# A change to a kernel

A Trainium2 kernel in raw Bass. Each change is traced through the code before it is run; then its result is given, and at the end why.

## The kernel

This version passes the check below. Parts that the changes do not touch are left out, as marked.

~~~python
from contextlib import ExitStack
import concourse.bass as bass
from concourse import mybir
F32 = mybir.dt.float32
BF16 = mybir.dt.bfloat16
I32 = mybir.dt.int32
U32 = mybir.dt.uint32
ALU = mybir.AluOpType
ACT = mybir.ActivationFunctionType
AX = mybir.AxisListType
P = 128
BIG = 1e38
EPS = 1e-5
def build_gnn_moe(nc, x, src, dst, Wsrc, bsrc, Wdst, bdst, Wval, bval, attn,
                  gate_w, gate_b, w1, b1, w2, b2, gamma, beta, out):
    N, D = x.shape
    E = src.shape[0]
    H = attn.shape[1]
    FH = D // H
    NE, _, F = w1.shape
    KB = D // P
    FB = F // P
    NT = -(-N // P)
    LAST = N - (NT - 1) * P
    J = 4
    R = 4
    COLS = -(-E // (P * R * J)) * R * J
    GROUPS = COLS // J
    REC = D + 2 * H
    ACC = D + H
    M1 = J + 1
    TB = 7
    NBATCH = NT // TB
    S2 = 2 * NT
    WR = 3
    GR = 3
    MT = 2 * (-(-(2 * NT * P + NE * (P - 1)) // (2 * P)))
    assert NT == TB * NBATCH and (NT - 3) % 2 == 0 and GROUPS % R == 0 and D == 256 and F == 512
    with ExitStack() as ctx:
        def sb(name, shape, dt=F32):
            return ctx.enter_context(nc.sbuf_tensor(name, shape, dt))
        def sem(name):
            return ctx.enter_context(nc.semaphore(name))
        def dram(name, shape, dt=F32):
            return nc.dram_tensor(name, shape, dt, kind="Internal").ap()
        sv_table = dram("sv_table", [NT * P, 2 * D])
        d_table = dram("d_table", [NT * P, D])
        d_pairs = dram("d_pairs", [NT * P, 2 * D])
        records = dram("records", [COLS * P, REC])
        lane_tails = dram("lane_tails", [P + 1, REC])
        expert_in = dram("expert_in", [MT * P, D])
        expert_out = dram("expert_out", [MT * P, D])
        node_x = sb("node_x", [P, NT, D])
        node_h = sb("node_h", [P, NT, D])
        src_all = sb("src_all", [P, COLS + R * J], I32)
        dst_all = sb("dst_all", [P, COLS + R * J], I32)
        same = sb("same", [P, COLS + J])
        minus_low = sb("minus_low", [P, COLS])
        dst_high = sb("dst_high", [P, COLS], BF16)
        PK = 2 * (J - 1)
# ... lines 61 to 65 left out
        arena = sb("arena", [P, 18200])
        def part(at, *shape):
            n = 1
            for d in shape:
                n *= d
            v = arena[:, at:at + n]
            return v if len(shape) == 1 else v.rearrange("p (a b) -> p a b", a=shape[0])
# ... lines 73 to 75 left out
        def pick_diag(b, n):
            if n < J:
                return fd[b][:, 2 + n // 2, (n % 2) * P:(n % 2 + 1) * P]
            return more_diag[:, b % 2, n - J, :]
# ... lines 80 to 92 left out
        iota_p = sb("iota_p", [P, 1])
        iota_f = sb("iota_f", [P, P])
# ... lines 95 to 106 left out
        prev_dst = sb("prev_dst", [P, 1], I32)
        chain = sb("chain", [P, 1])
        nflag = sb("nflag", [P, 8, NT])
        idx_last = sb("idx_last", [P, NT], I32)
        idx_tail = sb("idx_tail", [P, NT], I32)
        top_w = sb("top_w", [P, 2, NT])
        slot = sb("slot", [P, S2], I32)
        tile_expert = sb("tile_expert", [P, MT], I32)
        b1_of = sb("b1_of", [P, FB, MT])
        epsc = sb("epsc", [P, 1])
        ZC = MT * D // (GROUPS // R - 1)
        assert ZC * (GROUPS // R - 1) == MT * D and ZC % (2 * R) == 0 and ZC // 2 <= 8 * NT
        zeros = nflag[:, :, :].rearrange("p k t -> p (k t)")[:, 0:ZC // 2]
        psum = ctx.enter_context(nc.psum_tensor("psum", [P, 8 * 512], F32))
# ... lines 121 to 125 left out
        sv0f, sv1f, fd0f, fd1f, thf, msgf, rec0f, rec1f = (
            part(at, n) for at, n in ((0, 3584), (3584, 3584), (7168, 1792), (8960, 1792), (10752, 1792),
                                      (12544, 1848), (14392, 1904), (16296, 1904)))
# ... lines 129 to 158 left out
        W = NE * S2
# ... lines 160 to 177 left out
        gamma_sb = rec1f[:, 784:784 + D]
        beta_sb = rec1f[:, 1040:1040 + D]
        share_t = fd1f[0:NE, 0:TB * P]
        b2_ps = psum[:, 1024:1024 + TB * D]
        w1_sb = [v[:, 0:KB * F].rearrange("p (k f) -> p k f", k=KB) for v in (sv0f, sv0f[:, KB * F:], part(7168, KB * F))]
        w2_sb = [v[:, 0:FB * D].rearrange("p (k f) -> p k f", k=FB) for v in (sv1f, sv1f[:, FB * D:], msgf)]
        tok = [sv0f[:, 2048 + 256 * b:2304 + 256 * b] for b in range(2)]
        tokT = [sv0f[:, 2560 + 256 * b:2816 + 256 * b].rearrange("p (k c) -> p k c", k=KB) for b in range(2)]
        hidT = [sv1f[:, 2048 + 512 * b:2560 + 512 * b].rearrange("p (k c) -> p k c", k=FB) for b in range(2)]
        eout = [thf[:, 256 * b:256 * b + 256] for b in range(2)]
        fdf = part(7168, 3584)
        got = [[(sv0f, sv1f, fdf)[b][:, 1792 * k:1792 * (k + 1)].rearrange("p (t d) -> p t d", t=TB)
                for k in range(2)] for b in range(GR)]
        sizes = (2, 5, 7, 7, 7, 7, 7, 5, 2)
        assert sum(sizes) == NT and max(sizes) <= TB
        last_batches = [(sum(sizes[:c]), sum(sizes[:c + 1])) for c in range(len(sizes))]
        def gathered_by(c):
            return 16 * 2 * sum(sizes[c % GR:c + 1:GR])
        block = ctx.enter_context(nc.Block())
        x_loaded = [sem(f"x_loaded{c}") for c in range(NBATCH)]
        x_padded = sem("x_padded")
        edges_padded = sem("edges_padded")
        edges_loaded = sem("edges_loaded")
        weights_loaded = sem("weights_loaded")
# ... lines 202 to 204 left out
        zeros_stored = sem("zeros_stored")
# ... lines 206 to 258 left out
        tile_sums_kept = sem("tile_sums_kept")
        ranks = sem("ranks")
        slot_ready = sem("slot_ready")
        e_hot_ready = sem("e_hot_ready")
        b1_turned = sem("b1_turned")
        routing_done = sem("routing_done")
        tokens_sent = [sem(f"tokens_sent{c}") for c in range(NBATCH)]
        tok_loaded = [sem(f"tok_loaded{b}") for b in range(2)]
        w1_loaded = [sem(f"w1_loaded{b}") for b in range(WR)]
        w2_loaded = [sem(f"w2_loaded{b}") for b in range(WR)]
        tok_turned = sem("tok_turned")
        tokT_ready = sem("tokT_ready")
        hidden = sem("hidden")
        hidT_ready = sem("hidT_ready")
        expert_done = sem("expert_done")
        eout_ready = sem("eout_ready")
        eout_stored = [sem(f"eout_stored{b}") for b in range(2)]
        out_gathered = [sem(f"out_gathered{b}") for b in range(GR)]
# ... lines 277 to 306 left out
        hot_used = sem("hot_used")
        def node_tiles(eng, head, tail=None):
            first, steps = 7, 6
            for t in range(first):
# ... lines 311 to 321 left out
        def first_pass():
            for c in range(NBATCH + 1):
                for part_of_norm, tiles in ((0, range(0, 2)), (1, range(2, 3)), (2, range(3, 5)), (3, range(5, 7))):
                    if c < NBATCH:
                        yield "norm", part_of_norm, c
                    if c:
                        for k in tiles:
                            yield "tile", None, (c - 1) * TB + k
        def expert_tiles(eng, step):
            first, steps, rest = 4, 6, 2
            def turns_of(i):
                return lambda n, off=0: ((i + off) % n, (i + off) // n)
            def turns_in(p, k):
                return lambda n, off=0: ((k + off) % n, p * (steps // n) + (k + off) // n)
            for i in range(first):
                step(i, turns_of(i), i, False)
            assert (MT - first - rest) % steps == 0
            with eng.Fori(0, (MT - first - rest) // steps) as p:
                for k in range(first, first + steps):
                    step(p * steps + k, turns_in(p, k), k, False)
            for i in range(MT - rest, MT):
                step(i, turns_of(i), i, i == MT - 1)
        def edge_groups(eng, head, tail=None):
            for g in range(R):
                head(g, g, g)
                if tail and g:
                    tail(g - 1, g - 1, g - 1)
            with eng.Fori(1, GROUPS // R) as i:
                for b in range(R):
                    head(i * R + b, b, R + b)
                    if tail:
                        tail(i * R + (b - 1) if b else (i - 1) * R + (R - 1), (b - 1) % R, R + b - 1)
            if tail:
                tail(GROUPS - 1, R - 1, GROUPS - 1)
        def by_nodes_a_group(eng, loop):
            eng.wait_ge(span_known, 1)
            few = eng.value_load(few_nodes[0:1, 0:1], min_val=0, max_val=1)
            with eng.If(few == 1):
                loop(True)
            with eng.Else():
                loop(False)
        @block.sync
        def _(sp):
            def load_x(c):
                full = min(TB, (N - c * TB * P) // P)
                sp.dma_start(node_x[:, c * TB:c * TB + full, :],
                             x[c * TB * P:(c * TB + full) * P, :].rearrange("(t p) d -> p t d", p=P)).then_inc(x_loaded[c], 16)
                if full < TB:
                    sp.wait_ge(x_padded, 1)
                    sp.dma_start(node_x[0:LAST, NT - 1, :], x[(NT - 1) * P:N, :]).then_inc(x_loaded[c], 16)
# ... lines 372 to 393 left out
            def store_tile(t, s, least):
                sp.wait_ge(stage_ready, t + 1)
                sp.dma_start(sv_table[bass.ds(t * P, P), :], stage[s][:, 0:2 * D]).then_inc(stage_stored[s], 16)
                sp.dma_start(d_table[bass.ds(t * P, P), :], stage[s][:, 2 * D:3 * D]).then_inc(stage_stored[s], 16)
                sp.dma_start(d_pairs[bass.ds(t * P, P), 0:D], stage[s][:, 2 * D:3 * D]).then_inc(stage_stored[s], 16)
                if least == 0:
                    sp.dma_start(d_pairs[0:P - 1, D:2 * D], stage[s][1:P, 2 * D:3 * D]).then_inc(stage_stored[s], 16)
                else:
                    sp.dma_start(d_pairs[bass.ds(t * P - 1, P), D:2 * D], stage[s][:, 2 * D:3 * D]).then_inc(stage_stored[s], 16)
            node_tiles(sp, store_tile)
            rv = records.rearrange("(p j) r -> p j r", p=P)
            zero_rows = expert_in.rearrange("(p r) d -> p (r d)", p=P)
            sp.wait_ge(zeros_made, 1)
            def store_group(g, b, least):
                sp.wait_ge(side_ready, g + 1)
                sp.wait_ge(rec_ready, g + 1)
                sp.dma_start(rv[:, bass.ds(g * J, J), :], rec[b % 2]).then_inc(rec_stored[b % 2], 16)
                if b == 0 and least >= R:
                    sp.dma_start(zero_rows[:, bass.ds((g - R) * (ZC // R), ZC)].rearrange("p (a z) -> p a z", a=2),
                                 zeros.unsqueeze(1).to_broadcast([P, 2, ZC // 2])).then_inc(zeros_stored, 16)
            edge_groups(sp, store_group)
            for b in range(2):
                sp.wait_ge(rec_stored[b], 16 * (GROUPS // 2))
            sp.wait_ge(tail_ready, 2)
            sp.dma_start(lane_tails[0:P, :], tail_sb).then_inc(tail_stored, 16)
            sp.dma_start(lane_tails[P:P + 1, :], no_tail).then_inc(tail_stored, 16)
            sp.dma_start(gate_w_sb, gate_w.rearrange("(k p) e -> p k e", p=P)).then_inc(gate_loaded, 16)
            sp.dma_start(gate_b_sb, gate_b.rearrange("(a e) -> a e", a=1).to_broadcast([P, NE])).then_inc(gate_loaded, 16)
            sp.wait_ge(x2_ready, NBATCH)
            sp.dma_start(gamma_sb, gamma.rearrange("(a e) -> a e", a=1).to_broadcast([P, D])).then_inc(ffn_loaded, 16)
            sp.dma_start(beta_sb, beta.rearrange("(a e) -> a e", a=1).to_broadcast([P, D])).then_inc(ffn_loaded, 16)
# ... lines 425 to 427 left out
            def load_weights(i, w, least):
                e = sp.value_load(tile_expert[0:1, bass.ds(i, 1)], min_val=0, max_val=NE - 1)
                def load_them():
                    if least >= WR:
                        sp.wait_ge(hidden, i - WR + 1)
                    sp.dma_start(w1_sb[w].unsqueeze(1), w1[bass.ds(e, 1), :, :].rearrange("a (k p) f -> p a k f", p=P)).then_inc(w1_loaded[w], 16)
                    if least >= WR:
                        sp.wait_ge(expert_done, i - WR + 1)
                    sp.dma_start(w2_sb[w].unsqueeze(1), w2[bass.ds(e, 1), :, :].rearrange("a (k p) f -> p a k f", p=P)).then_inc(w2_loaded[w], 16)
                if least < WR:
                    load_them()
                else:
                    before = sp.value_load(tile_expert[0:1, bass.ds(i - WR, 1)], min_val=0, max_val=NE - 1)
                    with sp.If(e != before):
                        load_them()
                    with sp.Else():
                        sp.wait_ge(hidden, i - WR + 1)
                        sp.sem_inc(w1_loaded[w], 16)
                        sp.wait_ge(expert_done, i - WR + 1)
                        sp.sem_inc(w2_loaded[w], 16)
            for i in range(WR):
                load_weights(i, i, 0)
            for c in range(NBATCH):
                sp.wait_ge(tokens_sent[c], 16 * 2 * TB)
            def load_tok(i, b, again):
                if again:
                    sp.wait_ge(tok_turned, i - 1)
                sp.dma_start(tok[b], expert_in[bass.ds(i * P, P), :]).then_inc(tok_loaded[b], 16)
            load_tok(0, 0, False)
            def load_expert(i, turns, least, last):
                if not last:
                    load_tok(i + 1, turns(2, 1)[0], least >= 1)
                if least >= WR:
                    load_weights(i, turns(WR)[0], least)
            expert_tiles(sp, load_expert)
            for c, (a, z) in enumerate(last_batches):
                sp.wait_ge(out_ready, c + 1)
                full = min(z, N // P) - a
                sp.dma_start(out[a * P:(a + full) * P, :].rearrange("(t p) d -> p t d", p=P),
                             got[c % GR][0][:, 0:full, :]).then_inc(out_stored[c % GR], 16)
                if z == NT:
                    sp.dma_start(out[(NT - 1) * P:N, :], got[c % GR][0][0:LAST, full, :]).then_inc(out_stored[c % GR], 16)
            for b in range(GR):
                stores = len(sizes[b::GR]) + ((len(sizes) - 1) % GR == b)
                sp.wait_ge(out_stored[b], 16 * stores)
        @block.gpsimd
        def _(pool):
# ... lines 475 to 506 left out
            def gather_edges(few):
                def gather_group(g, b, least):
                    pool.wait_ge(idx_ready, g + 1)
                    pool.sem_inc(gathers_issued, 1)
                    for j in range(J):
                        pool.indirect_dma_start(sv[b][:, j, :], None, sv_table,
                                                bass.IndirectOffsetOnAxis(idx_src[b][:, j:j + 1], 0)).then_inc(gathered[b], 16)
                    if few:
                        pool.indirect_dma_start(fd[b][:, 0:2, :].rearrange("p a d -> p (a d)"), None, d_pairs[0:NT * P - 1, :],
                                                bass.IndirectOffsetOnAxis(idx_dst[b][:, 0:1], 0)).then_inc(gathered[b], 16)
                        return
                    for j in range(J):
                        pool.indirect_dma_start(fd[b][:, j, :], None, d_table,
                                                bass.IndirectOffsetOnAxis(idx_dst[b][:, j:j + 1], 0)).then_inc(gathered[b], 16)
                edge_groups(pool, gather_group)
            by_nodes_a_group(pool, gather_edges)
            pool.wait_ge(node_idx_ready, 2)
            for b in range(2):
                pool.wait_ge(rec_stored[b], 16 * (GROUPS // 2))
            for c in range(NBATCH):
                b = c % 2
                if c >= 2:
                    pool.wait_ge(node_used, c - 1)
                for k in range(TB):
                    t = c * TB + k
                    pool.indirect_dma_start(node_rec[b][:, k, :], None, records,
                                            bass.IndirectOffsetOnAxis(idx_last[:, t:t + 1], 0)).then_inc(node_gathered[b], 16)
                if c == 0:
                    pool.wait_ge(tail_stored, 32)
                for k in range(TB):
                    t = c * TB + k
                    pool.indirect_dma_start(node_car[b][:, k, :], None, lane_tails,
                                            bass.IndirectOffsetOnAxis(idx_tail[:, t:t + 1], 0)).then_inc(node_gathered[b], 16)
            pool.wait_ge(slot_ready, 1)
            pool.wait_ge(zeros_stored, 16 * (GROUPS // R - 1))
            for t in range(NT):
                for s in (t, NT + t):
                    pool.indirect_dma_start(expert_in, bass.IndirectOffsetOnAxis(slot[:, s:s + 1], 0),
                                            node_h[:, t, :], None).then_inc(tokens_sent[t // TB], 16)
            for b in range(2):
                pool.wait_ge(eout_stored[b], 16 * (MT // 2))
            for c, (a, z) in enumerate(last_batches):
                b = c % GR
                if c >= GR:
                    pool.wait_ge(out_stored[b], 16 * (c // GR))
                for k in range(z - a):
                    for h in range(2):
                        s = h * NT + a + k
                        pool.indirect_dma_start(got[b][h][:, k, :], None, expert_out,
                                                bass.IndirectOffsetOnAxis(slot[:, s:s + 1], 0)).then_inc(out_gathered[b], 16)
        @block.tensor
        def _(pe):
            pe.wait_ge(consts_made, 11)
            pe.wait_ge(weights_loaded, 16 * 3)
            for m in range(3):
                for k in range(KB):
# ... lines 563 to 567 left out
            def turn_tile(t, s, least):
                if least >= 2:
                    pe.wait_ge(hT_ready, t - 1)
                pe.wait_ge(row_ready, t + 1)
                for k in range(KB):
                    ins = pe.transpose(bank[s][:, k * P:(k + 1) * P], h_row[s][:, k * P:(k + 1) * P], ident[:, :])
                ins.then_inc(h_turned, 1)
            def project_tile(t, s, least):
                pe.wait_ge(hT_ready, t + 1)
                if least >= 2:
                    pe.wait_ge(stage_ready, t - 1)
                for k in range(KB):
                    pe.matmul(bank[2 + 2 * s][:, :], hT[s][:, k, :], wT[:, k, 0:2 * D], start=(k == 0), stop=(k == KB - 1))
                for k in range(KB):
                    ins = pe.matmul(bank[3 + 2 * s][:, 0:D], hT[s][:, k, :], wT[:, k, 2 * D:3 * D],
                                    start=(k == 0), stop=(k == KB - 1))
                ins.then_inc(projected, 1)
# ... lines 585 to 609 left out
            def count_degrees(g, b, first):
                pe.wait_ge(hot_ready, g + 1)
                pe.wait_ge(low_ready, g + 1)
                for j in range(J):
                    ins = pe.matmul(degree_ps, hot_low[b % 2][:, j, :], hot_high[b % 2][:, j, :],
                                    start=(first and j == 0), stop=False, skip_group_check=True)
                ins.then_inc(hot_used, 1)
            def score_group(g, b, least):
                q = b % 2
                if least >= 2:
                    pe.wait_ge(score_read, g - 1)
                pe.wait_ge(silu_ready, g + 1)
                for j in range(J):
                    for k in range(KB):
                        ins = pe.matmul(score_ps[q][:, j * H:(j + 1) * H], th[q][:, (j * KB + k) * P:(j * KB + k + 1) * P],
                                        attn_head[:, k, :], start=(k == 0), stop=(k == KB - 1))
                ins.then_inc(scored, 1)
                if least >= 1:
                    count_degrees(g - 1, b - 1, least == 1)
            def score_edges(few):
                edge_groups(pe, lambda g, b, least: turn_group(g, b, few, least), score_group)
                count_degrees(GROUPS - 1, R - 1, False)
# ... lines 632 to 634 left out
            pe.matmul(bank[7][:, 64:64 + NT], ones[:, :], nflag[:, 0, :], start=True, stop=True).then_inc(degrees_summed, 1)
            pe.wait_ge(rec_ready, GROUPS)
            pe.wait_ge(side_ready, GROUPS)
            pe.wait_ge(chain_ready, 1)
            tail = rec[1][:, J - 1, :]
# ... lines 640 to 699 left out
            def turn(i, turns, again):
                b, before = turns
                if again:
                    pe.wait_ge(tokT_ready, i - 1)
                pe.wait_ge(tok_loaded[b], before * 16 + 16)
                for k in range(KB):
                    ins = pe.transpose(bank[b][:, k * P:(k + 1) * P], tok[b][:, k * P:(k + 1) * P], ident[:, :])
                ins.then_inc(tok_turned, 1)
            def first_layer(i, b, weights, again):
                w, before = weights
                pe.wait_ge(tokT_ready, i + 1)
                pe.wait_ge(w1_loaded[w], before * 16 + 16)
                if again:
                    pe.wait_ge(hidT_ready, i - 1)
                for f in range(FB):
                    for k in range(KB):
                        ins = pe.matmul(bank[2 + b][:, f * P:(f + 1) * P], w1_sb[w][:, k, f * P:(f + 1) * P],
                                        tokT[b][:, k, :], start=(k == 0), stop=(k == KB - 1))
                ins.then_inc(hidden, 1)
            def second_layer(i, b, weights, again):
                w, before = weights
                pe.wait_ge(hidT_ready, i + 1)
                pe.wait_ge(w2_loaded[w], before * 16 + 16)
                if again:
                    pe.wait_ge(eout_ready, i - 1)
                for f in range(FB):
                    ins = pe.matmul(bank[4 + b][:, 0:D], hidT[b][:, f, :], w2_sb[w][:, f, :],
                                    start=(f == 0), stop=(f == FB - 1))
                ins.then_inc(expert_done, 1)
            turn(0, (0, 0), False)
            pe.wait_ge(base_ready, NBATCH)
            def expert_step(i, turns, least, last):
                if not last:
                    turn(i + 1, turns(2, 1), least >= 1)
                first_layer(i, turns(2)[0], turns(WR), least >= 2)
                if least >= 1:
                    second_layer(i - 1, turns(2, -1)[0], turns(WR, -1), least >= 3)
# ... lines 737 to 739 left out
        def _(act):
            def keep_weights():
                for n in range(6):
                    m, k = n // 2, n % 2
                    act.wait_ge(w_turned, n + 1)
                    act.copy(wT[:, k, m * D:(m + 1) * D], bank[n][:, 0:D]).then_inc(w_kept, 1)
            def keep_row(t):
                s = t % 2
                if t >= 2:
                    act.wait_ge(h_turned, t - 1)
                act.wait_ge(h_normed, t + 1)
                act.copy(h_row[s], node_h[:, t, :]).then_inc(row_ready, 1)
            def keep_hT(t):
                s = t % 2
                if t >= 2:
                    act.wait_ge(projected, t - 1)
                act.wait_ge(h_turned, t + 1)
                act.copy(hT[s].rearrange("p k c -> p (k c)"), bank[s][:, 0:2 * P]).then_inc(hT_ready, 1)
            act.wait_ge(consts_made, 4)
            roots = 0
            def take_root(at):
                tiles = slice(at * TB, (at + 1) * TB)
                act.activation(sd[:, tiles], mv[:, tiles, 1], ACT.Sqrt, bias=epsc[:, 0:1]).then_inc(sd_ready, 1)
            def keep_tile(t):
                keep_row(t)
                if t:
                    keep_hT(t - 1)
# ... lines 767 to 777 left out
            def place_picks(g, b):
                for n in range(PK):
                    ins = act.activation(pick_diag(b, n), ident[:, :], ACT.Copy,
                                         scale=pick[:, bass.ds(g * PK + n, 1)])
                ins.then_inc(pick_ready, 1)
            def tanh_group(g, b, few, least):
                q = b % 2
                if least >= 2:
                    act.wait_ge(scored, g - 1)
                act.wait_ge(z_ready, g + 1)
                act.activation(th[q], zT[q], ACT.Tanh, scale=0.5).then_inc(tanh_ready, 1)
                if few and least == 0:
                    place_picks(2, 2)
# ... lines 791 to 815 left out
            def weigh_edges(few):
                if few:
                    act.wait_ge(consts_made, 11)
                    for g in range(2):
                        place_picks(g, g)
                edge_groups(act, lambda g, b, least: tanh_group(g, b, few, least),
                            lambda g, b, least: exp_group(g, b, few, least))
# ... lines 823 to 854 left out
            def keep_tokT(i, b, again):
                if again:
                    act.wait_ge(hidden, i - 1)
                act.wait_ge(tok_turned, i + 1)
                act.copy(tokT[b].rearrange("p k c -> p (k c)"), bank[b][:, 0:2 * P]).then_inc(tokT_ready, 1)
            keep_tokT(0, 0, False)
            def store_eout(i, b):
                act.wait_ge(eout_ready, i + 1)
                act.dma_start(expert_out[bass.ds(i * P, P), :], eout[b]).then_inc(eout_stored[b], 16)
            def act_step(i, turns, least, last):
                b = turns(2)[0]
                if not last:
                    keep_tokT(i + 1, 1 - b, least >= 1)
                act.wait_ge(hidden, i + 1)
                if least >= 2:
                    act.wait_ge(expert_done, i - 1)
                for f in range(FB):
                    ins = act.activation(hidT[b][:, f, :], bank[2 + b][:, f * P:(f + 1) * P], ACT.Relu,
                                         bias=b1_of[:, f, bass.ds(i, 1)])
                ins.then_inc(hidT_ready, 1)
                if least >= 2:
                    store_eout(i - 2, b)
            expert_tiles(act, act_step)
            store_eout(MT - 2, 0)
            store_eout(MT - 1, 1)
            for c, (a, z) in enumerate(last_batches):
                act.wait_ge(y_var, c + 1)
                act.activation(sd[:, a:z], mv[:, a:z, 1], ACT.Sqrt,
                               bias=epsc[:, 0:1]).then_inc(y_sd, 1)
        @block.vector
        def _(dve):
            n0 = [0]
            def link(ins):
                n0[0] += 1
                ins.then_inc(p0, 1)
                dve.wait_ge(p0, n0[0])
            def tile_stats(v, tiles):
                for t in tiles:
                    ins = dve.bn_stats(stats[:, t, :], v[:, t, :])
                link(ins)
                for t in tiles:
                    ins = dve.bn_aggr(mv[:, t, :], stats[:, t, :])
                ins.then_inc(var_ready, 1)
            def normalize(v, to, tiles, roots):
                dve.wait_ge(sd_ready, roots)
                link(dve.reciprocal(rstd[:, tiles.start:tiles.stop], sd[:, tiles.start:tiles.stop]))
                for t in tiles:
                    ins = dve.tensor_scalar(to[:, t, :], v[:, t, :], mv[:, t, 0:1], rstd[:, t:t + 1],
                                            ALU.subtract, ALU.mult)
                return ins
            def add_bias(t):
                s = t % 2
                dve.wait_ge(projected, t + 1)
                if t >= 2:
                    dve.wait_ge(stage_stored[s], t // 2 * 64)
                dve.tensor_tensor(stage[s][:, 0:2 * D], bank[2 + 2 * s][:, :], bias3[:, 0:2 * D], ALU.add)
                dve.tensor_tensor(stage[s][:, 2 * D:3 * D], bank[3 + 2 * s][:, 0:D], bias3[:, 2 * D:3 * D],
                                  ALU.add).then_inc(stage_ready, 1)
            def edge_flags():
# ... lines 914 to 956 left out
                link(dve.tensor_reduce(span_part[:, :], low_f[:, GROUPS:2 * GROUPS], AX.X, ALU.max))
                dve.tensor_scalar(span_part[:, :], span_part[:, :], 1.0, None, ALU.is_le).then_inc(span_parts, 1)
                dve.memset(zeros, 0.0).then_inc(zeros_made, 1)
                yield
            flags = edge_flags()
            for kind, piece, at in first_pass():
# ... lines 963 to 970 left out
                if piece == 0:
                    dve.wait_ge(x_loaded[at], 16 if at < NBATCH - 1 else 32)
                    tile_stats(node_x, tiles)
                elif piece == 1:
# ... lines 975 to 977 left out
                else:
                    normalize(node_h, node_h, tiles, 2 * at + 2).then_inc(h_normed, TB)
            dve.wait_ge(span_summed, 1)
            link(dve.tensor_scalar(few_nodes[:, :], bank[7][:, 0:1], P - 0.5, None, ALU.is_ge))
# ... lines 982 to 988 left out
            def silu_group(g, b):
                q = b % 2
                dve.wait_ge(tanh_ready, g + 1)
                dve.scalar_tensor_tensor(out=th[q], in0=th[q], scalar=1.0, in1=zT[q],
                                         op0=ALU.add, op1=ALU.mult).then_inc(silu_ready, 1)
            STEPS = 2 + 3 + J + 3
            n = [0]
            def mark(ins):
                n[0] += 1
                ins.then_inc(e0, 1)
                return n[0]
            def done(g, count):
                dve.wait_ge(e0, g * STEPS + 2 + count)
            def cols(v, at, n):
                return v[:, bass.ds(at, n)]
            def open_group(g):
                mark(dve.tensor_scalar(seg_mask[:, 0:H * M1].rearrange("p (h j) -> p h j", h=H)[:, :, 1:M1],
                                       cols(same, g * J, J).unsqueeze(1).to_broadcast([P, H, J]),
                                       BIG, -BIG, ALU.mult, ALU.add))
                mark(dve.tensor_copy(score[:, :, 0:1], smax[:, :, J:M1]))
# ... lines 1009 to 1043 left out
                def high_half(a, z):
                    return dve.tensor_tensor(hot_high[q][:, a:z, :],
                                             iota_bf[:, 0:NT].unsqueeze(1).to_broadcast([P, z - a, NT]),
                                             cols(dst_high, col + a, z - a).unsqueeze(2).to_broadcast([P, z - a, NT]),
                                             ALU.is_equal)
# ... lines 1049 to 1064 left out
            def edge_step(g, b, least):
                if least >= 1:
                    maxima_group(g - 1, (b - 1) % R, least - 1)
                silu_group(g, b)
                if least >= 1:
                    sum_group(g - 1, (b - 1) % R, least - 1)
# ... lines 1071 to 1073 left out
            sum_group(GROUPS - 1, R - 1, GROUPS - 1)
            dve.wait_ge(rec_ready, GROUPS)
            m0 = [0]
            def link1(ins):
                m0[0] += 1
                ins.then_inc(p1, 1)
                dve.wait_ge(p1, m0[0])
            deg, cum, tot, incl, start, last, lane, has = (nflag[:, k, :] for k in range(8))
            dve.wait_ge(hot_used, GROUPS)
            dve.wait_ge(zeros_stored, 16 * (GROUPS // R - 1))
            dve.tensor_copy(deg, bank[6][:, 0:NT]).then_inc(degrees_kept, 1)
            link1(dve.tensor_copy(chain_wide, chain[:, 0:1].to_broadcast([P, P])))
            dve.drain().then_inc(chain_ready, 1)
            dve.wait_ge(degrees_summed, 1)
            link1(dve.tensor_copy(tot, bank[7][:, 64:64 + NT]))
            link1(dve.tensor_tensor_scan(incl, ones[:, 0:NT], tot, 0.0, ALU.mult, ALU.add))
# ... lines 1090 to 1101 left out
            link1(dve.tensor_scalar(lane, lane, float(P), None, ALU.add))
            dve.tensor_copy(idx_last[:, :], last).then_inc(node_idx_ready, 1)
            dve.tensor_copy(idx_tail[:, :], lane).then_inc(node_idx_ready, 1)
            link1(dve.tensor_scalar(has, deg, 1.0, None, ALU.min))
# ... lines 1106 to 1114 left out
            link1(dve.tensor_tensor(lane_exp[:, P + 1:2 * P], lane_max[:, 0:P - 1], lane_max[:, 1:P], ALU.subtract))
            dve.tensor_scalar(lane_exp[:, P:2 * P], lane_exp[:, P:2 * P], 0.0, None, ALU.min).then_inc(lane_moves, 1)
            dve.wait_ge(lane_moved, 1)
            dve.tensor_tensor(lane_exp[:, P:2 * P], lane_exp[:, P:2 * P], chainT[0:H, :], ALU.mult).then_inc(lane_factors, 1)
# ... lines 1119 to 1134 left out
            def link2(ins):
                k0[0] += 1
                ins.then_inc(p2, 1)
                dve.wait_ge(p2, k0[0])
            def join(c):
# ... lines 1140 to 1143 left out
                dve.tensor_tensor(moves[:, :, 0:H], own[:, :, ACC:REC], nmax, ALU.subtract)
                dve.tensor_tensor(moves[:, :, H:2 * H], before[:, :, ACC:REC], nmax, ALU.subtract).then_inc(moves_ready, 1)
                dve.wait_ge(moved_ready, c + 1)
                dve.tensor_tensor(own[:, :, D:ACC], own[:, :, D:ACC], moved[:, :, 0:H], ALU.mult)
# ... lines 1148 to 1156 left out
                link1(ins)
                dve.tensor_tensor(u_sb, own[:, :, 0:D], before[:, :, 0:D], ALU.add).then_inc(node_used, 1)
                dve.wait_ge(node_used, c + 1)
                dve.tensor_tensor(u_sb, u_sb, node_h[:, c * TB:(c + 1) * TB, :], ALU.add).then_inc(u_ready, 1)
            def residual(c):
                dve.wait_ge(u_tanh, c + 1)
                link1(dve.scalar_tensor_tensor(out=u_th, in0=u_th, scalar=1.0, in1=u_sb, op0=ALU.add, op1=ALU.mult))
                v = node_x[:, c * TB:(c + 1) * TB, :]
                dve.scalar_tensor_tensor(out=v, in0=u_th, scalar=0.5, in1=v, op0=ALU.mult, op1=ALU.add).then_inc(x2_ready, 1)
                dve.wait_ge(x2_ready, c + 1)
                for t in range(c * TB, (c + 1) * TB):
                    ins = dve.bn_stats(stats[:, t, :], node_x[:, t, :])
                link1(ins)
                for t in range(c * TB, (c + 1) * TB):
                    ins = dve.bn_aggr(mv[:, t, :], stats[:, t, :])
                ins.then_inc(y_var_ready, 1)
            def expert_input(c):
                dve.wait_ge(y_sd_ready, c + 1)
                tiles = slice(c * TB, (c + 1) * TB)
                link1(dve.reciprocal(rstd[:, tiles], sd[:, tiles]))
                dve.scalar_tensor_tensor(out=sd[:, tiles], in0=mv[:, tiles, 0], scalar=-1.0, in1=rstd[:, tiles],
                                         op0=ALU.mult, op1=ALU.mult).then_inc(y_moves_ready, 1)
# ... lines 1179 to 1192 left out
            for c in range(NBATCH + 2):
# ... lines 1194 to 1196 left out
                    join(c)
                if 1 <= c <= NBATCH:
                    expert_input(c - 1)
                if c == NBATCH + 1:
                    link2(dve.tensor_tensor(before_bf[:, :], upper[:, :], ident[:, :], ALU.subtract))
                    link2(dve.tensor_copy(ones_bf[:, :], ones[:, :]))
                    link2(dve.memset(restart, 1.0))
                    link2(dve.memset(restart.rearrange("p (e s) -> p e s", e=NE)[:, :, 0:1], 0.0))
                if c >= 2:
                    ins = top_two(c - 2)
            link1(ins)
            dve.tensor_tensor(top_w[:, 1, :], top8[:, :, 1], top8[:, :, 0], ALU.subtract).then_inc(gap_ready, 1)
            for k in range(2):
# ... lines 1210 to 1245 left out
            link2(dve.tensor_reduce(taken[:, 0:S2], place3.rearrange("p e s -> p s e"), AX.X, ALU.add))
            dve.tensor_copy(slot[:, :], taken[:, 0:S2]).then_inc(slot_ready, 1)
            dve.wait_ge(slot_ready, 1)
            ended = restart[:, 0:MT * 8]
# ... lines 1250 to 1257 left out
            link2(dve.tensor_copy(tile_expert[:, :], tile_of))
            dve.tensor_scalar(e_hot, tile_of[0:NE, :], iota_p[0:NE, 0:1], None, ALU.is_equal).then_inc(e_hot_ready, 1)
            c3 = fd1f[:, 0:NT * NE].rearrange("p (e t) -> p e t", e=NE)
            c4 = fd1f[:, NT * NE:2 * NT * NE].rearrange("p (e t) -> p e t", e=NE)
# ... lines 1262 to 1265 left out
            dve.wait_ge(b1_turned, 1)
            dve.tensor_copy(b1_of[:, :, :].rearrange("p k i -> p (k i)"), bank[0][:, 0:FB * MT]).then_inc(routing_done, 1)
            dve.wait_ge(ffn_loaded, 16 * 4)
            link2(dve.tensor_tensor(node_x[:, :, :], node_x[:, :, :],
                                    beta_sb.unsqueeze(1).to_broadcast([P, NT, D]), ALU.add))
            for c in range(NBATCH):
                dve.wait_ge(b2_ready, c + 1)
                dve.wait_ge(tokens_sent[c], 16 * 2 * TB)
                v = node_h[:, c * TB:(c + 1) * TB, :]
                dve.tensor_tensor(v, v, b2_ps.rearrange("p (t d) -> p t d", t=TB), ALU.add).then_inc(base_ready, 1)
            dve.wait_ge(base_ready, NBATCH)
            def keep_eout(i, turns, least, last):
                b, before = turns(2)
                dve.wait_ge(expert_done, i + 1)
                if least >= 2:
                    dve.wait_ge(eout_stored[b], before * 16)
                dve.tensor_copy(eout[b], bank[4 + b][:, 0:D]).then_inc(eout_ready, 1)
            expert_tiles(dve, keep_eout)
            for c in range(len(sizes) + 1):
                if c < len(sizes):
                    g0, g1 = got[c % GR]
                    tiles = range(*last_batches[c])
                    dve.wait_ge(out_gathered[c % GR], gathered_by(c))
                    for k, t in enumerate(tiles):
                        ins = dve.scalar_tensor_tensor(out=g1[:, k, :], in0=g1[:, k, :], scalar=top_w[:, 1, t:t + 1],
                                                       in1=node_h[:, t, :], op0=ALU.mult, op1=ALU.add)
                    link2(ins)
                    for k, t in enumerate(tiles):
                        ins = dve.scalar_tensor_tensor(out=g0[:, k, :], in0=g0[:, k, :], scalar=top_w[:, 0, t:t + 1],
# ... lines 1295 to 1315 left out
_NAMES = {"x": "x", "src": "src", "dst": "dst", "Wsrc": "L0_gnn_Wsrc", "bsrc": "L0_gnn_bsrc", "Wdst": "L0_gnn_Wdst",
# ... lines 1317 to 1319 left out
def kernel(**inputs):
# ... lines 1321 to 1325 left out
    for short, name in _NAMES.items():
        a = _np.ascontiguousarray(inputs[name])
        arrays[f"in_{short}"] = a
        args[short] = nc.dram_tensor(f"in_{short}", a.shape, mybir.dt.from_np(a.dtype), kind="ExternalInput").ap()
    shape = inputs["x"].shape
    out = nc.dram_tensor("out_0", shape, F32, kind="ExternalOutput").ap()
# ... lines 1332 to 1335 left out
~~~

## The check

Each version is built for the chip and then run in the instruction-level simulator with its race detector on. The run must end, and the outputs must be finite and agree with the reference within bounds. A version can fail by a data race, a semaphore race, a deadlock, NaN or inf, wrong values, a read of memory that it has not written, or a refusal by the build. The simulator fills memory that was never written with NaN and refuses most reads of bytes that still belong to an earlier tile.

## Change 1, to the kernel above

~~~diff
--- before.py
+++ after.py
@@ -48,10 +48,11 @@
         d_pairs = dram("d_pairs", [NT * P, 2 * D])
         records = dram("records", [COLS * P, REC])
         lane_tails = dram("lane_tails", [P + 1, REC])
-        expert_in = dram("expert_in", [MT * P, D])
-        expert_out = dram("expert_out", [MT * P, D])
+        expert_in = dram("expert_in", [MT * P, D + 1])
+        results = dram("results", [1 + S2 * P, D])
         node_x = sb("node_x", [P, NT, D])
-        node_h = sb("node_h", [P, NT, D])
+        node_rows = sb("node_rows", [P, NT, D + 1])
+        node_h = node_rows[:, :, 0:D]
         src_all = sb("src_all", [P, COLS + R * J], I32)
         dst_all = sb("dst_all", [P, COLS + R * J], I32)
         same = sb("same", [P, COLS + J])
@@ -110,6 +111,7 @@
         idx_last = sb("idx_last", [P, NT], I32)
         idx_tail = sb("idx_tail", [P, NT], I32)
         top_w = sb("top_w", [P, 2, NT])
+        result_row = [sb(f"result_row{w}", [P, 1], I32) for w in range(WR)]
         slot = sb("slot", [P, S2], I32)
         tile_expert = sb("tile_expert", [P, MT], I32)
         b1_of = sb("b1_of", [P, FB, MT])
@@ -181,7 +183,7 @@
         b2_ps = psum[:, 1024:1024 + TB * D]
         w1_sb = [v[:, 0:KB * F].rearrange("p (k f) -> p k f", k=KB) for v in (sv0f, sv0f[:, KB * F:], part(7168, KB * F))]
         w2_sb = [v[:, 0:FB * D].rearrange("p (k f) -> p k f", k=FB) for v in (sv1f, sv1f[:, FB * D:], msgf)]
-        tok = [sv0f[:, 2048 + 256 * b:2304 + 256 * b] for b in range(2)]
+        tok = [part(9984 + (D + 1) * b, D + 1) for b in range(2)]
         tokT = [sv0f[:, 2560 + 256 * b:2816 + 256 * b].rearrange("p (k c) -> p k c", k=KB) for b in range(2)]
         hidT = [sv1f[:, 2048 + 512 * b:2560 + 512 * b].rearrange("p (k c) -> p k c", k=FB) for b in range(2)]
         eout = [thf[:, 256 * b:256 * b + 256] for b in range(2)]
@@ -191,8 +193,6 @@
         sizes = (2, 5, 7, 7, 7, 7, 7, 5, 2)
         assert sum(sizes) == NT and max(sizes) <= TB
         last_batches = [(sum(sizes[:c]), sum(sizes[:c + 1])) for c in range(len(sizes))]
-        def gathered_by(c):
-            return 16 * 2 * sum(sizes[c % GR:c + 1:GR])
         block = ctx.enter_context(nc.Block())
         x_loaded = [sem(f"x_loaded{c}") for c in range(NBATCH)]
         x_padded = sem("x_padded")
@@ -262,7 +262,11 @@
         e_hot_ready = sem("e_hot_ready")
         b1_turned = sem("b1_turned")
         routing_done = sem("routing_done")
+        first_sent = [sem(f"first_sent{c}") for c in range(NBATCH)]
+        second_rows = sem("second_rows")
         tokens_sent = [sem(f"tokens_sent{c}") for c in range(NBATCH)]
+        rows_known = sem("rows_known")
+        eout_issued = sem("eout_issued")
         tok_loaded = [sem(f"tok_loaded{b}") for b in range(2)]
         w1_loaded = [sem(f"w1_loaded{b}") for b in range(WR)]
         w2_loaded = [sem(f"w2_loaded{b}") for b in range(WR)]
@@ -404,6 +408,7 @@
             rv = records.rearrange("(p j) r -> p j r", p=P)
             zero_rows = expert_in.rearrange("(p r) d -> p (r d)", p=P)
             sp.wait_ge(zeros_made, 1)
+            sp.dma_start(zero_rows[:, MT * D:], zeros[:, 0:MT]).then_inc(zeros_stored, 16)
             def store_group(g, b, least):
                 sp.wait_ge(side_ready, g + 1)
                 sp.wait_ge(rec_ready, g + 1)
@@ -448,10 +453,11 @@
             for i in range(WR):
                 load_weights(i, i, 0)
             for c in range(NBATCH):
-                sp.wait_ge(tokens_sent[c], 16 * 2 * TB)
+                sp.wait_ge(tokens_sent[c], 16 * TB)
             def load_tok(i, b, again):
                 if again:
                     sp.wait_ge(tok_turned, i - 1)
+                    sp.wait_ge(rows_known, i - 1)
                 sp.dma_start(tok[b], expert_in[bass.ds(i * P, P), :]).then_inc(tok_loaded[b], 16)
             load_tok(0, 0, False)
             def load_expert(i, turns, least, last):
@@ -538,22 +544,31 @@
                     pool.indirect_dma_start(node_car[b][:, k, :], None, lane_tails,
                                             bass.IndirectOffsetOnAxis(idx_tail[:, t:t + 1], 0)).then_inc(node_gathered[b], 16)
             pool.wait_ge(slot_ready, 1)
-            pool.wait_ge(zeros_stored, 16 * (GROUPS // R - 1))
-            for t in range(NT):
-                for s in (t, NT + t):
+            pool.wait_ge(zeros_stored, 16 * (GROUPS // R))
+            for h in range(2):
+                for t in range(NT):
+                    if h and t % TB == 0:
+                        pool.wait_ge(second_rows, t // TB + 1)
+                    s = h * NT + t
                     pool.indirect_dma_start(expert_in, bass.IndirectOffsetOnAxis(slot[:, s:s + 1], 0),
-                                            node_h[:, t, :], None).then_inc(tokens_sent[t // TB], 16)
+                                            node_rows[:, t, :], None).then_inc((first_sent, tokens_sent)[h][t // TB], 16)
+            def send_results(i, turns, least, last):
+                b, w = turns(2)[0], turns(WR)[0]
+                pool.wait_ge(eout_ready, i + 1)
+                pool.sem_inc(eout_issued, 1)
+                pool.indirect_dma_start(results, bass.IndirectOffsetOnAxis(result_row[w][:, 0:1], 0),
+                                        eout[b], None).then_inc(eout_stored[b], 16)
+            expert_tiles(pool, send_results)
             for b in range(2):
                 pool.wait_ge(eout_stored[b], 16 * (MT // 2))
             for c, (a, z) in enumerate(last_batches):
                 b = c % GR
                 if c >= GR:
                     pool.wait_ge(out_stored[b], 16 * (c // GR))
-                for k in range(z - a):
-                    for h in range(2):
-                        s = h * NT + a + k
-                        pool.indirect_dma_start(got[b][h][:, k, :], None, expert_out,
-                                                bass.IndirectOffsetOnAxis(slot[:, s:s + 1], 0)).then_inc(out_gathered[b], 16)
+                for h in range(2):
+                    at = 1 + (h * NT + a) * P
+                    pool.dma_start(got[b][h][:, 0:z - a, :],
+                                   results[at:at + (z - a) * P, :].rearrange("(t p) d -> p t d", p=P)).then_inc(out_gathered[b], 16)
         @block.tensor
         def _(pe):
             pe.wait_ge(consts_made, 11)
@@ -858,9 +873,6 @@
                 act.wait_ge(tok_turned, i + 1)
                 act.copy(tokT[b].rearrange("p k c -> p (k c)"), bank[b][:, 0:2 * P]).then_inc(tokT_ready, 1)
             keep_tokT(0, 0, False)
-            def store_eout(i, b):
-                act.wait_ge(eout_ready, i + 1)
-                act.dma_start(expert_out[bass.ds(i * P, P), :], eout[b]).then_inc(eout_stored[b], 16)
             def act_step(i, turns, least, last):
                 b = turns(2)[0]
                 if not last:
@@ -872,11 +884,7 @@
                     ins = act.activation(hidT[b][:, f, :], bank[2 + b][:, f * P:(f + 1) * P], ACT.Relu,
                                          bias=b1_of[:, f, bass.ds(i, 1)])
                 ins.then_inc(hidT_ready, 1)
-                if least >= 2:
-                    store_eout(i - 2, b)
             expert_tiles(act, act_step)
-            store_eout(MT - 2, 0)
-            store_eout(MT - 1, 1)
             for c, (a, z) in enumerate(last_batches):
                 act.wait_ge(y_var, c + 1)
                 act.activation(sd[:, a:z], mv[:, a:z, 1], ACT.Sqrt,
@@ -1080,7 +1088,7 @@
                 dve.wait_ge(p1, m0[0])
             deg, cum, tot, incl, start, last, lane, has = (nflag[:, k, :] for k in range(8))
             dve.wait_ge(hot_used, GROUPS)
-            dve.wait_ge(zeros_stored, 16 * (GROUPS // R - 1))
+            dve.wait_ge(zeros_stored, 16 * (GROUPS // R))
             dve.tensor_copy(deg, bank[6][:, 0:NT]).then_inc(degrees_kept, 1)
             link1(dve.tensor_copy(chain_wide, chain[:, 0:1].to_broadcast([P, P])))
             dve.drain().then_inc(chain_ready, 1)
@@ -1200,6 +1208,9 @@
                 if c == NBATCH + 1:
                     link2(dve.tensor_tensor(before_bf[:, :], upper[:, :], ident[:, :], ALU.subtract))
                     link2(dve.tensor_copy(ones_bf[:, :], ones[:, :]))
+                    own_row = node_rows[:, :, D]
+                    link2(dve.tensor_scalar(own_row, iota_f[:, 0:NT], float(P), iota_p[:, 0:1], ALU.mult, ALU.add))
+                    link2(dve.tensor_scalar(own_row, own_row, 1.0, None, ALU.add))
                     link2(dve.memset(restart, 1.0))
                     link2(dve.memset(restart.rearrange("p (e s) -> p e s", e=NE)[:, :, 0:1], 0.0))
                 if c >= 2:
@@ -1269,23 +1280,34 @@
             link2(dve.tensor_tensor(node_x[:, :, :], node_x[:, :, :],
                                     beta_sb.unsqueeze(1).to_broadcast([P, NT, D]), ALU.add))
             for c in range(NBATCH):
+                dve.wait_ge(first_sent[c], 16 * TB)
+                own_row = node_rows[:, c * TB:(c + 1) * TB, D]
+                dve.tensor_scalar(own_row, own_row, float(NT * P), None, ALU.add).then_inc(second_rows, 1)
+            for c in range(NBATCH):
                 dve.wait_ge(b2_ready, c + 1)
-                dve.wait_ge(tokens_sent[c], 16 * 2 * TB)
+                dve.wait_ge(tokens_sent[c], 16 * TB)
                 v = node_h[:, c * TB:(c + 1) * TB, :]
                 dve.tensor_tensor(v, v, b2_ps.rearrange("p (t d) -> p t d", t=TB), ALU.add).then_inc(base_ready, 1)
             dve.wait_ge(base_ready, NBATCH)
+            def place_rows(turns, off):
+                b, before = turns(2, off)
+                dve.wait_ge(tok_loaded[b], before * 16 + 16)
+                dve.tensor_copy(result_row[turns(WR, off)[0]][:, :], tok[b][:, D:D + 1]).then_inc(rows_known, 1)
+            place_rows(lambda n, off: (0, 0), 0)
             def keep_eout(i, turns, least, last):
                 b, before = turns(2)
-                dve.wait_ge(expert_done, i + 1)
                 if least >= 2:
                     dve.wait_ge(eout_stored[b], before * 16)
+                if not last:
+                    place_rows(turns, 1)
+                dve.wait_ge(expert_done, i + 1)
                 dve.tensor_copy(eout[b], bank[4 + b][:, 0:D]).then_inc(eout_ready, 1)
             expert_tiles(dve, keep_eout)
             for c in range(len(sizes) + 1):
                 if c < len(sizes):
                     g0, g1 = got[c % GR]
                     tiles = range(*last_batches[c])
-                    dve.wait_ge(out_gathered[c % GR], gathered_by(c))
+                    dve.wait_ge(out_gathered[c % GR], 16 * 2 * (c // GR + 1))
                     for k, t in enumerate(tiles):
                         ins = dve.scalar_tensor_tensor(out=g1[:, k, :], in0=g1[:, k, :], scalar=top_w[:, 1, t:t + 1],
                                                        in1=node_h[:, t, :], op0=ALU.mult, op1=ALU.add)
~~~

### Trace

1. Hunks in order.
 - `expert_in` becomes [MT*P, D+1]. `expert_out` is replaced by `results` [1+S2*P, D]. `node_h` becomes a view of `node_rows` [P, NT, D+1].
 - Three int32 tiles `result_row` [P,1] are added.
 - `tok` moves to arena columns 9984 and 10241, 257 wide each.
 - `gathered_by` goes. Semaphores `first_sent`, `second_rows`, `rows_known` and `eout_issued` come.
 - SP adds one zero store, a shorter `tokens_sent` wait and a `rows_known` wait.
 - Pool scatters tokens in two halves, scatters results in `send_results`, and reads them back with plain DMAs.
 - ACT loses `store_eout`.
 - DVE gets a new `zeros_stored` count, writes `own_row`, raises it, runs `place_rows`, and uses a new `out_gathered` count.

2. Sizes. `sizes` sums to NT=49, so NBATCH=7, S2=98 and S2*P=12544. The `expert_tiles` assertion needs MT divisible by 6; NE=16 gives MT=114, which fits. `results` has 12545 rows.

3. Zeroing. `zero_rows` is now 114*257 = 29298 columns per partition. The group stores cover (g-R)*(ZC/R) for g=4, 8, ..., which is 29184 = MT*D columns. `zero_rows[:, MT*D:]` is the remaining 114, matching `zeros[:, 0:MT]` if ZC//2 is at least 114. Is it? E is not printed, so the width cannot be fixed; the printed assertions allow 304 (GROUPS//R-1 = 48), for one. Stores number GROUPS//R-1 plus 1, equal to both new waits. The memset precedes through `zeros_made`, and DVE reuses `nflag` only after the full count.

4. Row numbers. At c == NBATCH+1, `own_row` becomes t*128+p, then +1, each under `link2`, which waits for completion. `slot_ready` comes later on DVE, so Pool's first-half scatter reads finished values. For t=0, p=0 the value is 1; for t=48, p=127 it is 6272. Raised by NT*P=6272, the second half runs 6273 to 12544, the last row of `results`. The readback base `1 + (h * NT + a) * P` agrees: h=1, a=0 gives 6273. All are exact in fp32. The `node_h` writers and readers printed touch columns 0 to 255, so column 256 is DVE's and the scatter's alone.

5. Does raising `own_row` overtake the first scatter? DVE waits `first_sent[c]` for 16*7, one increment of 16 per tile, all seven of that batch; a partial count cannot meet it. Pool waits `second_rows >= c+1` before the second half of batch c. For c=0: 112, raise, then `second_rows`=1; for c=6: 7. `tokens_sent[c]` at 112 follows, and DVE adds b2 into `node_h` only then. SP also waits it before `load_tok(0)`, and the first half is transitively complete. Closed.

6. Could this exchange hang? DVE reaches it after `ffn_loaded` and `routing_done`; the printed producers of those need no `tokens_sent`. PE's `turn(0)` stands before its `base_ready` wait, but its token needs only `second_rows`, which DVE produces before any `b2_ready` wait. No cycle in printed lines; the PE lines that produce `b2_ready` are left out.

7. New `tok` place. Columns 9984 to 10498 lie in `fd1f` (8960 to 10752). `share_t` ends at 9856, `w1_sb[2]` at 8192, and `msgf` starts at 12544; `c4` ends at 8960+1568=10528 and does overlap, but DVE is done with it before `second_rows`, so before `load_tok(0)`. `got[2][1]` spans 8960 to 10752 and does overlap. Its first write follows all `eout_stored`, hence all `eout_ready`, hence every `place_rows` and `expert_done`, hence all token transposes. Lines 160 to 177 may name more views there; they are left out.

8. Token reuse. SP's `load_tok(i)` waits `tok_turned >= i-1` and `rows_known >= i-1`. Tile 2 waits for 1 each, meaning tile 0 was both transposed and copied. A middle tile 50 waits for 49, covering tile 48 in the same buffer; tile 101 waits for 100. `tok_loaded[b]` therefore cannot climb to a later round before both PE and DVE pass it. PE and DVE use the same `before * 16 + 16`.

9. `result_row` reuse. At DVE step i, `place_rows` writes slot (i+1)%3, last used by tile i-2. `eout_stored[b] >= (i//2)*16` stands before it, and tile i-2 is the (i//2)-th store on b. For i=2 it waits 16 and writes slot 0 of tile 0; for i=100 it waits 800 for tile 98. At i=1 slot 2 is fresh. The last step, i=113, places nothing. The Trainium skill states that a DMA's full increment of 16 means its data landed, so the offsets and `eout` are free. Pool's wait `eout_ready >= i+1` also covers row i, copied one step earlier on the strict FIFO Vector queue.

10. Is there a loop of waits? DVE step i now needs `tok_loaded` of tile i+1 before finishing eout i. That load needs `tok_turned >= i` and `rows_known >= i`, the latter reached at step i-2. SP before it needs weights of tile i-1, meaning `hidden` and `expert_done >= i-3`. PE's `second_layer(i-4)` needs `eout_ready >= i-5`. All point backward; for i=4, loading tile 5 needs `rows_known` 4 and `expert_done` 1. Closed.

11. Removed ACT lines. With `store_eout` went ACT's `eout_ready` waits. The hidden buffer is still guarded by `expert_done >= i-1`, and the last roots by `y_var`. No remaining ACT access touches `eout` here.

12. Readback. Both `eout_stored` reach 16*57. Every real slot carries its own row number, so rows 1 to 12544 are all written. Each batch gives two DMAs of 16: 32 for c=0, 96 for c=6, equal to `16 * 2 * (c // GR + 1)`. `got` reuse keeps `out_stored`. Shapes are [P, z-a, D] on both sides.

13. Padding. 14592-12544=2048 rows hold zero and scatter to row 0, with duplicates inside one DMA and possibly across tiles i and i+1, which no semaphore orders. The Trainium skill warns that a repeated index keeps one writer's data and that same-queue DMAs are unordered. Does anyone read row 0? Every readback starts at row 1, so no value depends on it. A detector resolving indirect rows exactly could still object to this write-write overlap; printed code does not settle that. It remains the open risk.

14. Legality and space. Pool touches only SBUF and DRAM. The fp32 to int32 copy is a Vector operation. SBUF grows by 196 bytes plus three small tiles. `eout_issued` is never waited on in the printed lines, which is harmless.

15. Weighing. No certain fault emerges: counts, reuse distances and row numbers agree. The riskiest new access is the shared dump row 0, harmless in value because readback starts at `at = 1 + ...`. The next is `result_row`, closed by `dve.wait_ge(eout_stored[b], before * 16)`. The forecast is a pass, with a data race report on row 0 as the main alternative.

Verdict before the run: it passes the check (chance of passing: 70 in 100).

### Result

The version failed with a data race.

~~~text
RaceCondition: Single-core race (core 0)
WRITE(results) without proper synchronization with prior op WRITE(results) that updates eout_stored0 to 592, but this WRITE only waited on eout_stored0 >= 576. Both are SDMA packets (numbered per (queue, engine) ring, over the whole run, in the order their producers registered them): prior is packets on SWDGE queue 0 (qPoolDynamic) engines 0,1,2,3,4,5,6,7,8,9,10,11,12,13,14,15 (#1248 on engine 0); current is packets on SWDGE queue 0 (qPoolDynamic) engines 3,4,5,6,7,8,9,10,11,12,13,14,15 (#1249 on engine 0): the two DMAs spray these bytes over their engines differently (or the simulator does no [cut]
Prior Instruction I-1954 :  PL DMACopy out=[dt.float32@results_set:[[256, 12545], [1, 256]]] in=[dt.float32@arena_set+10752:[[18200, 128], [1, 256]], dt.int32@result_row0_set:[[1, 128], [1, 1]], R[Pool_last_index_1952]] queue=qPoolDynamic mode=Copy oob_is_err=True cce_op=AluOpType.bypass single_packet=False ant_dge_precooked=False  update:S[eout_stored0]+=16
Current Instruction I-1961 :  PL DMACopy out=[dt.float32@results_set:[[256, 12545], [1, 256]]] in=[dt.float32@arena_set+11008:[[18200, 128], [1, 256]], dt.int32@result_row1_set:[[1, 128], [1, 1]], R[Pool_last_index_1959]] queue=qPoolDynamic mode=Copy oob_is_err=True cce_op=AluOpType.bypass single_packet=False ant_dge_precooked=False  update:S[eout_stored1]+=16
~~~

## Trying a fix

Step 13 found it: padding slots of adjacent tiles all write row 0 of `results`. Prior I-1954 (`result_row0`, `eout_stored0` to 592) is tile 72; current I-1961 (`result_row1`, `eout_stored1`) is tile 73, ordered only after 576, tile 70. Each parity needs its own dump row.

~~~diff
--- before.py
+++ after.py
@@ -50,5 +50,5 @@
         lane_tails = dram("lane_tails", [P + 1, REC])
         expert_in = dram("expert_in", [MT * P, D + 1])
-        results = dram("results", [1 + S2 * P, D])
+        results = dram("results", [2 + S2 * P, D])
         node_x = sb("node_x", [P, NT, D])
         node_rows = sb("node_rows", [P, NT, D + 1])
@@ -567,5 +567,5 @@
                     pool.wait_ge(out_stored[b], 16 * (c // GR))
                 for h in range(2):
-                    at = 1 + (h * NT + a) * P
+                    at = 2 + (h * NT + a) * P
                     pool.dma_start(got[b][h][:, 0:z - a, :],
                                    results[at:at + (z - a) * P, :].rearrange("(t p) d -> p t d", p=P)).then_inc(out_gathered[b], 16)
@@ -1211,5 +1211,5 @@
                     own_row = node_rows[:, :, D]
                     link2(dve.tensor_scalar(own_row, iota_f[:, 0:NT], float(P), iota_p[:, 0:1], ALU.mult, ALU.add))
-                    link2(dve.tensor_scalar(own_row, own_row, 1.0, None, ALU.add))
+                    link2(dve.tensor_scalar(own_row, own_row, 2.0, None, ALU.add))
                     link2(dve.memset(restart, 1.0))
                     link2(dve.memset(restart.rearrange("p (e s) -> p e s", e=NE)[:, :, 0:1], 0.0))
@@ -1293,5 +1293,6 @@
                 b, before = turns(2, off)
                 dve.wait_ge(tok_loaded[b], before * 16 + 16)
-                dve.tensor_copy(result_row[turns(WR, off)[0]][:, :], tok[b][:, D:D + 1]).then_inc(rows_known, 1)
+                dve.tensor_scalar(result_row[turns(WR, off)[0]][:, :], tok[b][:, D:D + 1], float(b), None,
+                                  ALU.max).then_inc(rows_known, 1)
             place_rows(lambda n, off: (0, 0), 0)
             def keep_eout(i, turns, least, last):
~~~

Even tiles dump into row 0 and odd ones into row 1; real rows run 2 to 12545 and the readback starts at 2. Tiles of one parity are ordered by DVE's `eout_stored` wait and `eout_ready`. Semaphore counts stay. Remaining risks are the int32 output of `tensor_scalar`, repeats inside one DMA, and the tail after tile 73, which the failed run never reached. Chance of passing: 86 in 100.

The patched version passed the check.

The run confirms the parity rows: it passed with the waits unchanged and was not made on a chip. The patch cures the overlap between neighbouring tiles and keeps both stores in flight. Repeats inside one DMA remain, in rows never read back. "Each parity needs its own dump row" is too strong: a Pool wait on the other buffer's `eout_stored` would also do, but would give up that overlap.

## Why change 1 failed

Two DMA writes to the same bytes need the first one known complete before the second is issued; within one ring a later write is not ordered after an earlier one. That is the Trainium skill's rule on DMAs through one engine. The old kernel needed no such wait between neighbouring tiles, since it stored to `expert_out[bass.ds(i * P, P), :]`, disjoint per tile. On a chip only the content of row 0 would be uncertain; the chip was not run.

The trace in hindsight. Step 13 found the place: padding goes to row 0, "possibly across tiles i and i+1, which no semaphore orders". It then weighed only the value, and said of a detector that "printed code does not settle that". Step 15 forecast a pass because row 0 is "harmless in value".

The check, however, fails a version for a data race as such, whether or not the bytes are read. The missing order was computable: `send_results` waits only on `eout_ready`, and step 9's wait `eout_stored[b] >= (i//2)*16` covers tile i-2 on the same buffer, never tile i-1. What the printed code left open was whether, and which, neighbouring tiles both hold padding.

The recounted numbers of steps 8 and 10 hold. No second fault showed: the patched version passed.

To carry over. When a change scatters padding to a shared dump row from DMAs that are in flight together, check for every two of them that a completion wait separates them or that they dump into different rows. That nobody reads the row protects the result, but not against a race check.
